# A change to a kernel

A Trainium2 kernel in raw Bass. Each change is traced through the code before it is run; then its result is given, and at the end why.

## The inputs

The reference program's inputs, by name, type and shape:

~~~text
L0_attn_hidden_states: float32 [4, 1024, 256]
L0_attn_cons_vec: float32 [16]
L0_attn_Wq: float32 [256, 256]
L0_attn_bq: float32 [256]
L0_attn_Wk: float32 [256, 256]
L0_attn_bk: float32 [256]
L0_attn_Wv: float32 [256, 256]
L0_attn_bv: float32 [256]
L0_attn_cg_W: float32 [256, 16]
L0_attn_cg_b: float32 [16]
L0_attn_am_W: float32 [16, 16]
L0_attn_am_b: float32 [16]
L0_attn_ca_Win: float32 [256, 768]
L0_attn_ca_bin: float32 [768]
L0_attn_ca_Wout: float32 [256, 256]
L0_attn_ca_bout: float32 [256]
L0_attn_mc_Win: float32 [256, 768]
L0_attn_mc_bin: float32 [768]
L0_attn_mc_Wout: float32 [256, 256]
L0_attn_mc_bout: float32 [256]
L0_attn_Wo: float32 [256, 256]
L0_attn_bo: float32 [256]
L0_ffn_router_w: float32 [256, 8]
L0_ffn_router_b: float32 [8]
L0_ffn_we_gate: float32 [8, 256, 256]
L0_ffn_we_up: float32 [8, 256, 256]
L0_ffn_we_down: float32 [8, 256, 256]
L1_attn_Wq: float32 [256, 256]
L1_attn_Wk: float32 [256, 256]
L1_attn_Wv: float32 [256, 256]
L1_attn_Wo: float32 [256, 256]
L1_attn_alpha_raw: float32 [1, 16, 1, 1]
L1_attn_beta_raw: float32 [1, 16, 1, 1]
L1_ffn_gate_w: float32 [16, 256]
L1_ffn_Wg: float32 [16, 1024, 256]
L1_ffn_Wu: float32 [16, 1024, 256]
L1_ffn_Wd: float32 [16, 256, 1024]
L1_ffn_Sg: float32 [512, 256]
L1_ffn_Su: float32 [512, 256]
L1_ffn_Sd: float32 [256, 512]
~~~

## The kernel

This version passes the check below. Parts that the changes do not touch are left out, as marked.

~~~python
import concourse.bass as bass
from concourse import mybir
from contextlib import ExitStack
F32 = mybir.dt.float32
BF16 = mybir.dt.bfloat16
I32 = mybir.dt.int32
ALU = mybir.AluOpType
ACT = mybir.ActivationFunctionType
AX = mybir.AxisListType
P = 128
B, T, D = 4, 1024, 256
N = B * T
# ... lines 13 to 16 left out
H16, HD16 = 16, 16
# ... lines 18 to 21 left out
CAUSAL_W = 0.7
# ... lines 23 to 29 left out
        self.sem, self.names, self.n, self.at = sem, list(names), len(names), 0
        self.index = {x: k for k, x in enumerate(self.names)}
    def start(self, eng):
        eng.sem_inc(self.sem, self.n)
    def value(self, i, name, back=0):
        return (i + (1 - back)) * self.n + (self.index[name] + 1)
    def wait(self, eng, i, name, back=0, alone=False):
        eng.wait_ge(self.sem, self.value(i, name, back))
        if alone:
            apart(eng, self.passed)
    def done(self, ins, name):
        self.turn(name)
        return ins.then_inc(self.sem, 1)
# ... lines 43 to 50 left out
        self.sem, self.base = sem, 0
    def wait(self, eng, value):
        eng.wait_ge(self.sem, self.base + value)
    def up(self, ins, by=1):
        return ins.then_inc(self.sem, by)
    def start(self, eng, by):
        eng.sem_inc(self.sem, by)
class Moves:
    def __init__(self, sem, n=1, credit=1):
        self.sem, self.n, self.credit = sem, n, credit
    def start(self, eng):
        eng.sem_inc(self.sem, 16 * self.n)
    def wait(self, eng, i, back=0):
        eng.wait_ge(self.sem, (i + (1 + self.credit - back)) * (16 * self.n))
    def done(self, dma):
        return dma.then_inc(self.sem, 16)
# ... lines 67 to 70 left out
    def sb(self, name, shape, dt=F32):
        return self.ctx.enter_context(self.nc.sbuf_tensor(f"{self.name}_{name}", shape, dt))
# ... lines 73 to 76 left out
    def sem(self, name):
        sem = self.lent["free"].pop(0) if self.lent["free"] else self.kept(name)
        self.sems.append(sem)
        return sem
    def steps(self, name, names):
        return Steps(self.sem(name), names, self.passed)
# ... lines 83 to 108 left out
def fill_identity(nc, pool, ident, made, before=0):
# ... lines 110 to 114 left out
    last = full
# ... lines 116 to 129 left out
def project_hidden(nc, io, scr):
    with ExitStack() as ctx:
        st = Stage(nc, ctx, "proj", scr)
# ... lines 133 to 148 left out
        BANKS = 7
# ... lines 150 to 154 left out
        dve_names = []
# ... lines 156 to 158 left out
        mm = st.steps("mm", jobs)
        act_s = st.steps("act", [x for x in jobs if x[1] in on_act])
        dve_s = st.steps("dve", dve_names)
        emptied = lambda job: act_s if job[1] in on_act else dve_s
        loaded = [st.moves(f"loaded{j}", credit=0, kept=True) for j in range(2)]
        stored = {x: st.moves(f"stored_{x}", n) for x, n in {"q": KD, "k": KD, "v": 2}.items()}
        stored |= {(x, j): st.moves(f"stored_{x}{j}") for x in WHOLE for j in range(2)}
        s_w, s_modps, s_modb = st.sem("weights"), st.sem("modps"), st.sem("modb")
# ... lines 167 to 222 left out
        def _(act):
            act.wait_ge(s_modb, 2)
            act_s.start(act)
            with act.Fori(0, NCH // 2) as i:
                for n, job in enumerate(jobs):
# ... lines 228 to 231 left out
                    if kind == "mod":
                        dve_s.wait(act, i, (1 - j, "q", m), back=1 - j)
                        ins = nc.scalar.activation(mod[:, m, :], bank[n % BANKS][:], ACT.Sigmoid, bias=modb[:, m:m + 1])
                    elif kind in WHOLE:
                        if m == 0:
                            stored[kind, j].wait(act, i, back=1)
                        ins = nc.scalar.activation(whole[kind][j][:, m, :], bank[n % BANKS][:], ACT.Identity,
                                                   bias=bias[kind][:, m:m + 1])
                    else:
                        dve_s.wait(act, i, split_names((1 - j, kind, m), PARTS[kind])[-1], back=1 - j)
                        ins = nc.scalar.activation(full[kind][:, m, :], bank[n % BANKS][:], ACT.Identity,
# ... lines 243 to 283 left out
def quad_attention(nc, scr, name, parts_q, parts_k, v, out):
# ... lines 285 to 291 left out
    with ExitStack() as ctx:
        st = Stage(nc, ctx, name, scr)
        SLOTS, NPROBS, RING = 3, 4, 3
# ... lines 295 to 297 left out
        ident = st.sb("ident", [P, P], BF16)
# ... lines 299 to 310 left out
        s_made, s_set = st.sem("made"), st.sem("set")
# ... lines 312 to 364 left out
        def _(pe):
# ... lines 366 to 369 left out
            def maxima(m, pair):
                g, h, half, x = split(m)
# ... lines 372 to 384 left out
            def scores(u, i):
                g, h, half, t = split(u)
# ... lines 387 to 397 left out
            def values(u):
                g, h, half, t = split(u)
# ... lines 400 to 426 left out
        def _(act):
# ... lines 428 to 438 left out
            for u in range(UNITS):
                g, h, half, t = split(u)
# ... lines 441 to 491 left out
        def _(pool):
            G = nc.gpsimd
# ... lines 494 to 537 left out
def pair_attention(nc, scr, name, q, k, v, out):
# ... lines 539 to 544 left out
    with ExitStack() as ctx:
        st = Stage(nc, ctx, name, scr)
        SLOTS = 3
# ... lines 548 to 550 left out
        ident = st.sb("ident", [P, P], BF16)
# ... lines 552 to 566 left out
        s_made, s_set = st.sem("made"), st.sem("set")
# ... lines 568 to 599 left out
        def _(pe):
            def maxima(m):
                p, g, h, x = unit(m)
                s, t, half = p % SLOTS, h * TT + x // 2, x % 2
# ... lines 604 to 705 left out
        def _(dve):
# ... lines 707 to 716 left out
            def make_shift(g):
# ... lines 718 to 722 left out
                V.tensor_reduce(least[g % 2][:], mx[g % 2][:], AX.X, ALU.max, negate=True).then_inc(s_low, 1)
# ... lines 724 to 748 left out
        def _(pool):
            G = nc.gpsimd
            fill_identity(nc, pool, ident[:], s_made)
            def norm(g):
# ... lines 753 to 756 left out
                G.tensor_tensor(res[g % 2][:], got[:], inv[:], ALU.mult).then_inc(s_res, 1)
            for u in range(UNITS):
                g, t = u // KT, u % KT
                pool.wait_ge(s_exp, u + 1)
                if t == 1:
                    if g >= 2:
                        pool.wait_ge(s_tot, g - 1)
                    G.tensor_tensor(total[g % 2][:], probs[(u - 1) % NPROBS][:], probs[u % NPROBS][:], ALU.add).then_inc(s_add, 1)
                elif t:
                    pool.wait_ge(s_add, g * (KT - 1) + t - 1)
                    G.tensor_tensor(total[g % 2][:], total[g % 2][:], probs[u % NPROBS][:], ALU.add).then_inc(s_add, 1)
# ... lines 768 to 770 left out
def mix_and_project(nc, io, scr):
    with ExitStack() as ctx:
        st = Stage(nc, ctx, "mix", scr)
# ... lines 774 to 783 left out
        BANKS = 8
# ... lines 785 to 787 left out
        dve_names = []
        for j, kind, m in jobs:
            dve_names += [(j, kind, m)] * (kind in ("mix", "v"))
        mm = st.steps("mm", jobs)
        act_s = st.steps("act", [x for x in jobs if x[1] != "v"])
        dve_s = st.steps("dve", dve_names)
        emptied = lambda job: dve_s if job[1] == "v" else act_s
        loaded = [st.moves(f"loaded{j}", 2, credit=0, kept=True) for j in range(2)]
        stored = {"v": st.moves("stored_v"), "mix": st.moves("stored_mix", 1)}
        stored |= {(x, j): st.moves(f"stored_{x}{j}") for x in WHOLE for j in range(2)}
        s_w, s_b = st.sem("weights"), st.sem("bias")
# ... lines 799 to 806 left out
        def _(sp):
# ... lines 808 to 810 left out
            with sp.Fori(0, B) as i:
                for j in range(2):
                    here = slice(j * CH, (j + 1) * CH)
                    dve_s.wait(sp, i, (j, "mix", KD - 1), alone=True)
                    stored["mix"].done(sp.dma_start(rows(scr["mixed"][bass.ds(i * D, D), here]), mixed[j][:]))
                    for kind in WHOLE:
                        act_s.wait(sp, i, (j, kind, KD - 1), alone=True)
                        stored[kind, j].done(sp.dma_start(rows(scr[kind + "3"][bass.ds(i * D, D), here]), whole[kind][j][:]))
                    dve_s.wait(sp, i, (j, *LAST), alone=True)
# ... lines 820 to 831 left out
        def _(pe):
            pe.wait_ge(s_w, 16 * len(weights))
# ... lines 834 to 852 left out
        def _(act):
            act.wait_ge(s_b, 1)
            act_s.start(act)
            with act.Fori(0, B) as i:
                for n, job in enumerate(jobs):
# ... lines 858 to 861 left out
                    if kind == "mix":
                        dve_s.wait(act, i, (1 - j, "mix", m), back=1 - j)
                        ins = nc.scalar.activation(share[:, m, :], bank[n % BANKS][:], ACT.Identity, bias=b_scaled[:, m:m + 1], scale=CAUSAL_W)
                    else:
                        if m == 0:
                            stored[kind, j].wait(act, i, back=1)
                        ins = nc.scalar.activation(whole[kind][j][:, m, :], bank[n % BANKS][:], ACT.Identity, bias=bias[kind][:, m:m + 1])
                    act_s.done(ins, job)
        @block.vector
        def _(dve):
            dve.wait_ge(s_w, 16 * len(weights))
# ... lines 873 to 893 left out
def norm_start(nc, dve, dve_s, i, j, y, stats, mv, var, tiles=TT, summed=True):
# ... lines 895 to 898 left out
    for t in range(tiles):
        dve_s.wait(dve, i, (j, "stats", t), alone=True)
# ... lines 901 to 903 left out
def norm_end(nc, dve, dve_s, act_s, i, j, y, mv, std, inv, out, tiles=TT):
# ... lines 905 to 910 left out
def meta_output(nc, io, scr):
    with ExitStack() as ctx:
        st = Stage(nc, ctx, "close", scr)
        w = {x: st.sb("w_" + x, [P, KD, D]) for x in ("mix", "out")}
        b_mix, b_scaled, b_out = st.sb("b_mix", [P, KD]), st.sb("b_scaled", [P, KD]), st.sb("b_out", [P, D])
        ident, wr = st.sb("ident", [P, P]), st.sb("wr", [P, KD, NE8])
# ... lines 917 to 926 left out
        BANKS = 8
# ... lines 928 to 930 left out
        mm = st.steps("mm", jobs)
        act_names, dve_names = [], []
# ... lines 933 to 935 left out
        act_s, dve_s = st.steps("act", act_names), st.steps("dve", dve_names)
        pool_s = st.steps("pool", [(j, t) for j in range(2) for t in range(TT)])
        taken = lambda job: (dve_s, (job[0], "summed", job[2])) if job[1] == "out" else (act_s, job)
        loaded = [st.moves(f"loaded{j}", 3, credit=0, kept=True) for j in range(2)]
        stored = st.moves("stored")
        s_w, s_b, s_made, s_last = st.sem("weights"), st.sem("bias"), st.sem("made"), st.sem("last_router")
# ... lines 942 to 955 left out
        def _(pool):
            fill_identity(nc, pool, ident[:], s_made)
            pool.wait_ge(s_w, 16 * len(weights))
# ... lines 959 to 964 left out
            with pool.Fori(0, B) as i:
                for j in range(2):
                    dve_s.wait(pool, i, (j, "mix", KD - 1), back=1)
                    pool_s.wait(pool, i, (j, TT - 1), back=1)
# ... lines 969 to 975 left out
        def _(pe):
            pe.wait_ge(s_w, 16 * len(weights))
# ... lines 978 to 1010 left out
            act_s.wait(pe, B - 1, (1, "turn", KD - 1))
            s, name = taken(jobs[max(m for m in range(len(jobs)) if m % BANKS == 0)])
            s.wait(pe, B - 1, name)
            route(bank[0], newT[1]).then_inc(s_last, 1)
        @block.scalar
        def _(act):
# ... lines 1017 to 1035 left out
            nc.scalar.activation(scr["logits"][:, N // P:N // P + TT, :], by_expert(bank[0]), ACT.Copy).then_inc(s_last, 1)
        @block.vector
        def _(dve):
            dve.wait_ge(s_w, 16 * len(weights))
# ... lines 1040 to 1042 left out
            with dve.Fori(0, B) as i:
                for j in range(2):
# ... lines 1045 to 1050 left out
                    for t in range(TT):
                        mm.wait(dve, i, (j, "out", t))
                        pool_s.wait(dve, i, (j, t))
# ... lines 1054 to 1064 left out
def routed_experts(nc, io, scr):
    E, W = NE8, 2 * D
    NONE = 3e38
    G8 = 8
    with ExitStack() as ctx:
        st = Stage(nc, ctx, "top2", scr)
        wgu, wd = st.sb("wgu", [P, KD, E, W]), st.sb("wd", [P, KD, E, D])
        br, ident = st.sb("br", [P, E]), st.sb("ident", [P, P])
        full = lambda n, dt=F32: st.sb(n, [P, NT32, E], dt)
        each = lambda n, dt=F32: st.sb(n, [P, 2, NT32], dt)
# ... lines 1075 to 1106 left out
        s_in, s_w, s_made, c_ = st.sem("in"), st.sem("weights"), st.sem("made"), st.sem("chain")
# ... lines 1108 to 1116 left out
        def _(sp):
            load_all(sp, [(br[:], io["L0_ffn_router_b"].partition_broadcast(P))], s_in)
            for e in range(E):
                sp.dma_start(wgu[:, :, e, 0:D], rows(io["L0_ffn_we_gate"][e])).then_inc(s_w, 16)
                sp.dma_start(wgu[:, :, e, D:W], rows(io["L0_ffn_we_up"][e])).then_inc(s_w, 16)
                sp.dma_start(wd[:, :, e, :], rows(io["L0_ffn_we_down"][e])).then_inc(s_w, 16)
# ... lines 1123 to 1126 left out
        def _(pool):
            G = nc.gpsimd
# ... lines 1129 to 1131 left out
            G.memset(ones[:], 1.0).then_inc(s_made, 1)
            G.memset(below[:], 1.0).then_inc(s_made, 1)
            pool.wait_ge(s_made, 5)
            G.affine_select(out=below[:], in_=below[:], compare_op=ALU.is_gt, fill=0.0, base=0, pattern=[[1, P]], channel_multiplier=-1).then_inc(s_made, 1)
# ... lines 1136 to 1159 left out
        def _(pe):
# ... lines 1161 to 1166 left out
            nc.tensor.matmul(total, ones[:], run[1][:, NT32 - 1, :], start=False, stop=True, skip_group_check=True).then_inc(s_pre, 1)
# ... lines 1168 to 1205 left out
            pe.wait_ge(s_w, 16 * 3 * E)
# ... lines 1207 to 1223 left out
        def _(act):
            act.wait_ge(s_diff, 1)
            nc.scalar.activation(ex[:], diff[:], ACT.Exp).then_inc(s_ex, 1)
            def x_out(i):
# ... lines 1228 to 1230 left out
                nc.scalar.activation(xT[i % 2][:].rearrange("p k n -> p (k n)"), xps[i % 2][:, 0:D], ACT.Copy).then_inc(s_xT, 1)
# ... lines 1232 to 1236 left out
            def h_out(i):
# ... lines 1238 to 1240 left out
                nc.scalar.activation(hT[i % 2][:].rearrange("p k n -> p (k n)"), hps[:, 0:D], ACT.Copy).then_inc(s_hT, 1)
# ... lines 1242 to 1250 left out
        def _(dve):
            V, tt = nc.vector, nc.vector.tensor_tensor
            n = [0]
            def step(ins):
                n[0] += 1
                ins.then_inc(c_, 1)
# ... lines 1257 to 1341 left out
def add_routed(nc, io, scr):
    with ExitStack() as ctx:
        st = Stage(nc, ctx, "blend", scr)
        ident, shares = st.sb("ident", [P, P]), st.sb("shares", [P, 2, NT32])
# ... lines 1346 to 1352 left out
        dve_names, act_names = [], []
# ... lines 1354 to 1356 left out
        mm, act_s, dve_s = st.steps("mm", jobs), st.steps("act", act_names), st.steps("dve", dve_names)
        loaded = [st.moves(f"loaded{j}", 3) for j in range(2)]
        stored, storedT = st.moves("stored"), st.moves("storedT")
        s_in, s_made = st.sem("in"), st.sem("made")
# ... lines 1361 to 1425 left out
HH = 2
HP = H16 // HH
C64 = 64
NC64 = T // C64
SUB = 16
# ... lines 1431 to 1434 left out
def memory_projections(nc, io, scr):
    with ExitStack() as ctx:
        st = Stage(nc, ctx, "mproj", scr)
        wq, wkv = st.sb("wq", [P, KD, D]), st.sb("wkv", [P, KD, 2 * D])
        ident = st.sb("ident", [P, P])
# ... lines 1440 to 1458 left out
        mm = st.steps("mm", jobs)
# ... lines 1460 to 1468 left out
        dve_names = []
# ... lines 1470 to 1476 left out
        act_s, dve_s = st.steps("act", act_names), st.steps("dve", dve_names)
        pool_s = st.steps("pool", [("far", n) for n in range(len(far))] + [(x, i) for i in range(SUB - 1, 0, -1) for x in ("share", "rows")])
        PARTS = ((0, 0, HP), (1, 0, HP // 2), (1, HP // 2, HP))
        loaded = st.moves("loaded", credit=0, kept=True)
        stored = {x: st.moves("stored_" + x, HH if x in ("v", "s") else 1) for x in ("q", "v", "kT", "s")}
        s_w, s_made, s_alpha = st.sem("weights"), st.sem("made"), st.sem("alpha")
# ... lines 1483 to 1486 left out
        def _(sp):
# ... lines 1488 to 1490 left out
            with sp.Fori(0, N // GROUP) as g:
# ... lines 1492 to 1498 left out
                act_s.wait(sp, g, ("kT", HH - 1, QUADS - 1))
                stored["kT"].done(sp.dma_start(rows(scr["kT"])[:, :, group], laid[:]))
                dve_s.wait(sp, g, ("rows", 1, 1))
                pool_s.wait(sp, g, ("rows", 1))
# ... lines 1503 to 1523 left out
        def _(pool):
            fill_identity(nc, pool, ident[:], s_made)
            pool_s.start(pool)
            with pool.Fori(0, N // GROUP) as g:
# ... lines 1528 to 1536 left out
                for i in range(SUB - 1, 0, -1):
                    pool_s.done(share(nc.gpsimd, other[0], i, PARTS[2]), ("share", i))
                    pool_s.wait(pool, g, ("share", i))
                    pool_s.done(add(nc.gpsimd, other[0], i, PARTS[2]), ("rows", i))
                    pool_s.wait(pool, g, ("rows", i))
        @block.tensor
        def _(pe):
            pe.wait_ge(s_w, 16 * len(weights))
# ... lines 1545 to 1570 left out
        def _(act):
            act.wait_ge(s_w, 16 * len(weights))
            nc.scalar.activation(minus_alpha[:], minus_alpha[:], ACT.Sigmoid).then_inc(s_alpha, 1)
            act_s.start(act)
            with act.Fori(0, N // GROUP) as g:
                for job in jobs:
# ... lines 1577 to 1592 left out
                    else:
                        if (m, c) == (0, 0):
                            stored["kT"].wait(act, g, back=1)
# ... lines 1596 to 1601 left out
        def _(dve):
# ... lines 1603 to 1608 left out
            with dve.Fori(0, N // GROUP) as g:
                for c in range(QUADS):
# ... lines 1611 to 1619 left out
                    if c == 0:
                        mm.wait(dve, g, ("kT", HH - 1, QUADS - 1), back=1)
                        act_s.wait(dve, g, "copy", back=1)
                    for t in range(TT):
                        dve_s.done(tt(k[:, :, c * TT + t, :].rearrange("p a (h d) -> p a h d", d=HD16),
                                      bank[2 + t][:, 0:D].rearrange("p (a h d) -> p a h d", a=HH, d=HD16),
                                      inv[:, t * H16:(t + 1) * H16].rearrange("p (a h) -> p a h", a=HH).unsqueeze(3).broadcast_to([P, HH, HP, HD16]),
                                      ALU.mult), ("k", t, c))
                dve_s.wait(dve, g, ("k", TT - 1, QUADS - 1))
                def total(products, i, hp):
                    return nc.vector.tensor_reduce(A[:, hp, i, :, 0:i], by_token(products, i), AX.X, ALU.add)
                for n, (f, e) in enumerate(zip(far, near)):
# ... lines 1632 to 1635 left out
                    pool_s.wait(dve, g, ("far", n))
# ... lines 1637 to 1641 left out
                for hp in range(HH):
                    dve_s.done(tt(A[:, hp], A[:, hp], minus_alpha[:, hp * HP:(hp + 1) * HP].unsqueeze(1).unsqueeze(3)
                                  .broadcast_to([P, SUB, HP, SUB]), ALU.mult), ("scaled", hp))
# ... lines 1645 to 1654 left out
def fill_blocks(nc, pool, blocks, made, before):
    G = nc.gpsimd
    G.memset(blocks, 1.0).then_inc(made, 1)
    pool.wait_ge(made, before + 1)
    G.affine_select(out=blocks, in_=blocks, compare_op=ALU.is_ge, fill=0.0, base=0, pattern=[[-HD16, HP]], channel_multiplier=1).then_inc(made, 1)
    pool.wait_ge(made, before + 2)
    G.affine_select(out=blocks, in_=blocks, compare_op=ALU.is_ge, fill=0.0, base=HD16 - 1, pattern=[[HD16, HP]], channel_multiplier=-1).then_inc(made, 1)
def memory_steps(nc, io, scr):
    SPC = C64 // SUB
    W = 32
    with ExitStack() as ctx:
        st = Stage(nc, ctx, "steps", scr)
        two = lambda n, s: [st.sb(f"{n}{j}", s) for j in range(2)]
        kT = two("kT", [P, HH, B, C64])
        v, s_ = two("v", [P, SPC, D]), two("s", [P, SPC, D])
        raw, gates = st.sb("raw", [P, HH]), st.sb("gates", [P, HH])
        beta, beta_row = st.sb("beta", [P, H16]), st.sb("beta_row", [P, D])
# ... lines 1672 to 1693 stand in the diff
        block = st.block()
        @block.sync
        def _(sp):
            load_all(sp, [(raw[:], column(io["m_alpha16"])), (beta[:], io["m_beta"].partition_broadcast(P))], s_w)
# ... lines 1698 to 1703 stand in the diff
                    for to, src in ((v, "v4"), (s_, "s4")):
                        loaded[j].done(sp.dma_start(to[j][W * b:W * b + SUB], scr[src][toks, :].rearrange("(s r) n -> r s n", r=SUB)))
                for half in range(HH):
                    loaded[j].done(sp.dma_start(kT[j][:, half], scr["kT"][half * P:(half + 1) * P, :]
                                                .rearrange("p (b t) -> p b t", b=B)[:, :, bass.ds(c * C64, C64)]))
            with sp.Fori(0, NC64 // 2) as i:
                for j in range(2):
# ... lines 1711 to 1719 stand in the diff
        def _(pool):
            fill_blocks(nc, pool, blocks[:], s_made, 0)
            pool.wait_ge(s_gate, 3)
            nc.gpsimd.tensor_scalar(beta_row[:].rearrange("p (h d) -> p h d", d=HD16), beta[:].unsqueeze(2).broadcast_to([P, H16, HD16]),
                                    2.0, None, ALU.mult).then_inc(s_gate, 1)
            pool.wait_ge(s_gate, 4)
            pool_s.start(pool)
            with pool.Fori(0, NC64 // 2) as i:
                for j in range(2):
                    loaded[j].wait(pool, i)
                    pool_s.done(nc.gpsimd.tensor_tensor(v[j][:], v[j][:], beta_row[:].unsqueeze(1).broadcast_to([P, SPC, D]), ALU.mult), f"v{j}")
        @block.scalar
        def _(act):
            act.wait_ge(s_w, 32)
            nc.scalar.activation(gates[:], raw[:], ACT.Sigmoid).then_inc(s_gate, 1)
            nc.scalar.activation(beta[:], beta[:], ACT.Sigmoid).then_inc(s_gate, 1)
            act.wait_ge(s_gate, 3)
            act_s.start(act)
            with act.Fori(0, NC64 // 2) as i:
                for j in range(2):
                    loaded[j].wait(act, i)
# ... lines 1741 to 1758 stand in the diff
                    if u == 0:
                        act_s.wait(pe, i, f"kT{j}")
                    dve_s.wait(pe, i, (jb, ub, "N", 0), back)
                    mm.done(from_memories(i, j, u, 0), (j, u, "Y", 0))
                    dve_s.wait(pe, i, (jb, ub, "U", 1), back)
                    mm.done(to_memories(jb, ub, 1), (j, u, "N", 1))
                    dve_s.wait(pe, i, (j, u, "U", 0))
                    mm.done(to_memories(j, u, 0), (j, u, "N", 0))
# ... lines 1767 to 1769 left out
        def _(dve):
            V = nc.vector
            for a in (*v, *s_, *U, *Nb):
                last = V.memset(a[:], 0.0)
            last.then_inc(s_zero, 1)
            dve.wait_ge(s_gate, 1)
            V.tensor_scalar(gates[:], gates[:], -0.5, None, ALU.mult).then_inc(s_gate, 1)
            dve.wait_ge(s_made, 3)
            V.tensor_copy(mask[:], blocks[:].unsqueeze(2).broadcast_to([P, HP, HD16])).then_inc(s_made, 1)
            dve.wait_ge(s_made, 4)
            dve.wait_ge(s_zero, 1)
            dve_s.start(dve)
            masks = mask[:].rearrange("p h d -> p (h d)").unsqueeze(1).broadcast_to([P, B, HP * HD16])
            def make_U(i, j, u, half):
                mm.wait(dve, i, (j, u, "Y", half))
                for b in range(B):
# ... lines 1786 to 1809 stand in the diff
    MEM_W = 0.1
    SCALE = float(HD16) ** -0.5
    NEG = -3e38
    PAIRS = H16 // 2
    with ExitStack() as ctx:
        st = Stage(nc, ctx, "chunk", scr)
# ... lines 1816 to 1831 stand in the diff
        mx, sums, rec = (two(n, [P, H16]) for n in ("mx", "sums", "rec"))
        probsT = two("probsT", [P, PAIRS, P])
        ctxT = two("ctxT", [P, HH, P])
        y, new = st.sb("y", [P, J, D]), st.sb("new", [P, J, D])
        newT = each("newT", [P, KD, P])
        stats, mv = st.sb("stats", [P, J, 6]), st.sb("mv", [P, J, 2])
        var, std, inv = st.sb("var", [P, J]), st.sb("std", [P, J]), st.sb("inv", [P, J])
# ... lines 1839 to 1843 left out
        memps = st.ps("mem_turned", [P, 2, HH, P])
        def order(first, later):
            names = []
            for j in range(J + 1):
                names += [(j, x) for x in first] * (j < J) + [(j - 1, x) for x in later] * (j > 0)
            return names
        alone = lambda x: [(j, x) for j in range(J)]
        pe_order = order(["scores", "mem"], []) + order(["turn"], ["ctx", "out"]) + alone("newT")
        act_order = order(["mem"], ["probs"]) + order(["probsT"], ["ctxT"]) + [(0, "sqrt")] + alone("newT")
# ... lines 1853 to 1859 stand in the diff
        s_w, s_made, s_zero = st.sem("weights"), st.sem("made"), st.sem("zero")
        block = st.block()
        @block.sync
        def _(sp):
            load_all(sp, [(wo[:], rows(io["m_WoT"]))], s_w)
            sp.wait_ge(s_zero, 1)
            for s in loaded:
                s.start(sp)
            with sp.Fori(0, B) as b:
                with sp.Fori(0, T // P // J) as ii:
                    i = b * (T // P // J) + ii
                    for j in range(J):
                        toks = bass.ds((J * i + j) * P, P)
                        dve_s.wait(sp, i, (0, "summed", j), back=1)
# ... lines 1874 to 1881 stand in the diff
                                              scr["v4"][bass.ds((J * i + j) * P + c * C64, C64), :]
                                              .rearrange("t (r a d) -> a t r d", a=2, d=HD16)[a]))
                        assert len(moves) == NL
                        for dst, src in moves:
                            loaded[j].done(sp.dma_start(dst, src))
        @block.gpsimd
        def _(pool):
            fill_identity(nc, pool, ident[:], s_made)
            G = nc.gpsimd
            fill_blocks(nc, pool, blocks[:], s_made, 2)
            G.memset(causal[:], 0.0).then_inc(s_made, 1)
            for c in range(2):
                pool.wait_ge(s_made, 6 + c)
# ... lines 1895 to 1902 stand in the diff
                    loaded[j].wait(pool, i)
                    mm.wait(pool, i, ((j - 2) % J, "scores"), back=(j < 2))
                    for c in range(2):
                        for h in range(HH):
# ... lines 1907 to 1922 stand in the diff
                    o, back = (j - 1) % J, j == 0
                    if step == "scores":
                        pool_s.wait(pe, i, (j, "kexp"))
                        dve_s.wait(pe, i, (o, "s1"), back)
                        for c in range(2):
                            for h in range(HH):
                                last = nc.tensor.matmul(scores[c * C64:(c + 1) * C64, h * HP:(h + 1) * HP, :].rearrange("p h k -> p (h k)"),
# ... lines 1930 to 1940 stand in the diff
                        for r in range(PAIRS):
                            last = nc.tensor.transpose(turned[:, r, :], normed[j][:, 2 * r:2 * r + 2, :].rearrange("p a k -> p (a k)"), ident[:])
                    if step == "ctx":
                        act_s.wait(pe, i, (o, "ctxT") if j else (j, "probsT"))
                        for c in range(2):
                            toks = slice(c * C64, (c + 1) * C64)
                            for h in range(HH):
                                nc.tensor.matmul(ctxps[h][:, toks], mturn[j][:, c, h, :], qT[j][:, h, toks], start=True, stop=False)
# ... lines 1949 to 1951 left out
                    if step == "out":
# ... lines 1953 to 1955 left out
                        else:
                            act_s.wait(pe, i, (J - 1, "newT"), back=1)
                        for kd in range(KD):
                            last = nc.tensor.matmul(outps, ctxT[j][:, kd, :], wo[:, kd, :], start=(kd == 0), stop=(kd == KD - 1))
                    if step == "newT":
# ... lines 1961 to 1963 left out
                        for m in range(KD):
                            last = nc.tensor.transpose(newps[:, m, :], new[:, j, m * P:(m + 1) * P], ident[:])
                    mm.done(last, (j, step))
        @block.scalar
        def _(act):
            act_s.start(act)
            stored.start(act)
            storedT.start(act)
            with act.Fori(0, N // P // J) as i:
# ... lines 1973 to 1979 stand in the diff
                    if step == "probsT":
                        mm.wait(act, i, (j, "turn"))
                        ins = nc.scalar.activation(probsT[j][:], turned[:], ACT.Copy)
                    if step == "ctxT":
                        mm.wait(act, i, (j, "ctx"))
                        for h in range(HH):
                            ins = nc.scalar.activation(ctxT[j][:, h, :], ctxps[h][:], ACT.Copy)
                    if step == "sqrt":
                        dve_s.wait(act, i, (0, "eps"))
                        ins = nc.scalar.activation(std[:], var[:], ACT.Sqrt)
                    if step == "newT":
                        mm.wait(act, i, (j, "newT"))
                        storedT.wait(act, i, back=1)
                        ins = nc.scalar.activation(newT[j][:], newps, ACT.Copy)
                    act_s.done(ins, (j, step))
                    if step == "newT":
                        act_s.wait(act, i, (j, "newT"))
                        toks = bass.ds((J * i + j) * P, P)
                        storedT.done(act.dma_start(rows(scr["x3T"])[:, :, toks], newT[j][:]))
                stored.done(act.dma_start(scr["x3"][bass.ts(i, J * P), :].rearrange("(t p) n -> p t n", p=P), new[:]))
            stored.wait(act, N // P // J - 1)
            storedT.wait(act, N // P // J - 1)
        @block.vector
        def _(dve):
            V = nc.vector
            for j in range(J):
# ... lines 2006 to 2012 stand in the diff
                for j, step in order(first, later):
                    o2, back2 = (j - 2) % J, j < 2
                    if step == "s1":
                        mm.wait(dve, i, (j, "scores"))
                        ins = V.tensor_tensor(s1[j][:], scores[:], causal[:].unsqueeze(1).broadcast_to([P, H16, C64]), ALU.add)
                    if step == "mx":
                        dve_s.wait(dve, i, (j, "s1"))
                        ins = V.tensor_reduce(mx[j][:], s1[j][:], AX.X, ALU.max)
                    if step == "s2":
                        dve_s.wait(dve, i, (j, "mx"))
                        act_s.wait(dve, i, (o2, "probs"), back2)
                        ins = V.tensor_tensor(s2[j][:], s1[j][:], heads(mx[j]), ALU.subtract)
                    if step == "sums":
                        act_s.wait(dve, i, (j, "probs"))
                        ins = V.tensor_reduce(sums[j][:], probs[j][:], AX.X, ALU.add)
                    if step == "rec":
                        dve_s.wait(dve, i, (j, "sums"))
                        ins = V.reciprocal(rec[j][:], sums[j][:])
                    if step == "normed":
                        dve_s.wait(dve, i, (j, "rec"))
                        mm.wait(dve, i, (j, "turn"), back=1)
                        ins = V.tensor_tensor(normed[j][:], probs[j][:], heads(rec[j]), ALU.mult)
                    dve_s.done(ins, (j, step))
                for j in range(J):
# ... lines 2037 to 2039 left out
                norm_start(nc, dve, dve_s, i, 0, y, stats, mv, var, J)
                stored.wait(dve, i, back=1)
                mm.wait(dve, i, (J - 1, "newT"), back=1)
                norm_end(nc, dve, dve_s, act_s, i, 0, y, mv, std, inv, new, J)
# ... lines 2044 to 2049 left out
def shared_expert_and_choice(nc, io, scr):
    F = NT * NE
    VALS = 5
    FT = FS // P
# ... lines 2054 to 2057 left out
    with ExitStack() as ctx:
        st = Stage(nc, ctx, "choose", scr)
# ... lines 2060 to 2086 left out
        two = lambda n, s: [st.sb(f"{n}{j}", s) for j in range(2)]
        gel, up, h, down = two("gelu", [P, CH]), two("up", [P, CH]), st.sb("h", [P, FT, CH]), two("down", [P, D])
        bank = {k: [st.ps(f"{k}{j}", [P, CH]) for j in range(2)] for k in ("g", "u", "d")}
        mm, act_s = st.steps("mm_shared", JOBS), st.steps("act_shared", JOBS)
        pool_s = st.steps("pool_shared", [("h", f) for f in range(FT)] + [("y", t) for t in range(TT)])
        loaded, stored = st.moves("loaded_x"), st.moves("stored_y")
        s_w, s_xT, s_router = st.sem("weights"), st.sem("loaded_xT"), st.sem("router")
        two_before = lambda kind, m, n: ((kind, (m - 2) % n), m < 2)
        c_ = st.sem("chain")
        s_st, s_made, s_mm, s_ex = st.sem("stored"), st.sem("made"), st.sem("mm"), st.sem("ex")
# ... lines 2097 to 2100 left out
        def _(sp):
# ... lines 2102 to 2106 left out
            with sp.Fori(0, NCH) as i:
                by_tile = lambda a: a[bass.ts(i, CH), :].rearrange("(t p) n -> p t n", p=P)
                pool_s.wait(sp, i, ("y", TT - 1), back=1)
                loaded.done(sp.dma_start(x[:], by_tile(scr["x3"])))
                pool_s.wait(sp, i, ("y", TT - 1))
# ... lines 2112 to 2118 left out
        def _(pool):
            G = nc.gpsimd
            G.memset(ones[:], 1.0).then_inc(s_made, 1)
            G.memset(below[:], 1.0).then_inc(s_made, 1)
            pool.wait_ge(s_made, 2)
            G.affine_select(out=below[:], in_=below[:], compare_op=ALU.is_gt, fill=0.0, base=0, pattern=[[1, P]], channel_multiplier=-1).then_inc(s_made, 1)
            G.iota(cols[:], pattern=[[1, P]], base=0, channel_multiplier=0, allow_small_or_imprecise_dtypes=True).then_inc(s_made, 1)
            G.iota(tile_no[:], pattern=[[1, NT], [0, NE]], base=0, channel_multiplier=0, allow_small_or_imprecise_dtypes=True).then_inc(s_made, 1)
            G.iota(tok_no[:], pattern=[[0, 1]], base=0, channel_multiplier=1, allow_small_or_imprecise_dtypes=True).then_inc(s_made, 1)
# ... lines 2128 to 2141 left out
        def _(act):
            act.wait_ge(s_router, 1)
            nc.scalar.activation(lg[:], cnt[:], ACT.Copy).then_inc(s_router, 1)
# ... lines 2145 to 2147 left out
            with act.Fori(0, NCH) as i:
                for kind, m in JOBS:
                    mm.wait(act, i, (kind, m))
                    (_, b), back = two_before(kind, m, FT if kind != "d" else TT)
                    if kind != "u":
                        pool_s.wait(act, i, ("h" if kind == "g" else "y", b), back)
# ... lines 2154 to 2158 left out
        def _(pe):
# ... lines 2160 to 2162 left out
            def shared(i, jobs):
                for kind, m in jobs:
                    name, back = two_before(kind, m, FT if kind != "d" else TT)
                    act_s.wait(pe, i, name, back)
                    if (kind, m) == ("d", 0):
                        pool_s.wait(pe, i, ("h", FT - 1))
# ... lines 2169 to 2182 left out
            pe.wait_ge(s_w, 16 * 3)
# ... lines 2184 to 2203 left out
            for t in range(NT):
                shared(NCH - 1, JOBS[t // 2:t // 2 + 1] if t % 2 == 0 else [])
                pe.wait_ge(s_hot, t + 1)
                for e in range(NE):
                    last = nc.tensor.matmul(slots[:, e, :], hot[t % 2][:, e, :], B_[:, t, e, :], start=(t == 0 and e == 0), stop=(t == NT - 1),
                                            skip_group_check=True)
                last.then_inc(s_used, 1)
        @block.vector
        def _(dve):
            V, tt = nc.vector, nc.vector.tensor_tensor
            n = [0]
            def step(ins):
                n[0] += 1
                ins.then_inc(c_, 1)
# ... lines 2218 to 2221 left out
            V.tensor_reduce(top[:], lg[:], AX.X, ALU.max).then_inc(s_red, 1)
# ... lines 2223 to 2230 left out
            with dve.Fori(0, BITS) as b:
# ... lines 2232 to 2236 left out
                V.tensor_reduce(count[:], cnt[:].rearrange("p t e -> p e t"), AX.X, ALU.add).then_inc(s_cnt, 1)
# ... lines 2238 to 2297 left out
def chosen_experts(nc, io, scr):
    FT = FE // P
    with ExitStack() as ctx:
        st = Stage(nc, ctx, "expert", scr)
# ... lines 2302 to 2304 left out
        ident = st.sb("ident", [P, P])
# ... lines 2306 to 2321 left out
        mm = st.steps("mm", jobs)
        act_s = st.steps("act", [x for x in jobs if x[1] in ("g", "turn")])
        dve_s = st.steps("dve", [x for x in jobs if x[1] in ("u", "d")])
# ... lines 2325 to 2330 left out
        s_in, s_made = st.sem("in"), st.sem("made")
# ... lines 2332 to 2347 left out
        def _(pool):
            G = nc.gpsimd
# ... lines 2350 to 2354 left out
            def gather(i, j):
# ... lines 2356 to 2358 left out
                for a in range(CT):
                    picked.wait(pool, i, (j, a), alone=True)
                    gathered[j].done(G.indirect_dma_start(out=xg[j][:, a, :], out_offset=None, in_=scr["x3"],
                                                          in_offset=bass.IndirectOffsetOnAxis(ap=idx[j][a][:], axis=0)))
            def scatter(i, j):
                dve_s.wait(pool, i, (j, "d", CT - 1), alone=True)
# ... lines 2365 to 2441 left out
        st = Stage(nc, ctx, "final", scr)
# ... lines 2443 to 2446 left out
        dve_s = st.steps("dve", [x for j in range(2) for x in norm_names(j)])
        act_s = st.steps("act", [(j, "sqrt") for j in range(2)])
        loaded = [st.moves(f"loaded{j}") for j in range(2)]
        stored = [st.moves(f"stored{j}") for j in range(2)]
# ... lines 2451 to 2482 left out
def build(nc, io):
    def d(name, shape, dt=F32):
        return nc.dram_tensor("scratch_" + name, shape, dt, kind="Internal").ap()
    by_head, by_feature, by_token = (B * D, T), (D, N), (N, D)
    scr = {n + "_part": d(n + "_part", (c, *by_head), BF16) for n, c in (("q", 3), ("k", 3))}
    scr |= {n: d(n, by_head) for n in ("q2", "k2", "q3", "k3", "ctx1", "ctx2", "ctx3", "mixed")}
    scr |= {"v1": d("v1", (N, H16 * 32))}
    scr |= {"y2": d("y2", (2 * N + NTILES * P, D)), "shares": d("shares", (P, 2, NT32))}
# ... lines 2491 to 2497 stand in the diff
    passed = ctx.enter_context(nc.semaphore("passed"))
    scr |= {"passed": passed, "lent": {"free": [], "resting": []}}
    scr["logits"] = ctx.enter_context(nc.sbuf_tensor("router_logits", [P, NT32 + TT, NE8], F32))
    project_hidden(nc, io, scr)
    quad_attention(nc, scr, "modulated", scr["q_part"], scr["k_part"], scr["v1"], scr["ctx1"])
# ... lines 2503 to 2514 left out
def kernel(**inputs):
# ... lines 2516 to 2541 left out
    return r.results[0]["out"].reshape(B, T, D)
~~~

## The check

Each version is built for the chip and then run in the instruction-level simulator with its race detector on. The run must end, and the outputs must be finite and agree with the reference within bounds. A version can fail by a data race, a semaphore race, a deadlock, NaN or inf, wrong values, a read of memory that it has not written, or a refusal by the build. The simulator fills memory that was never written with NaN and refuses most reads of bytes that still belong to an earlier tile.

## Change 1, to the kernel above

~~~diff
--- before.py
+++ after.py
@@ -1672,22 +1672,20 @@
         blocks = st.sb("blocks", [P, HP])
         mask = st.sb("mask", [P, HP, HD16])
         Nb = two("N", [P, B, HP * HD16])
-        masked = two("masked", [P, B, HP * HD16])
         U = two("U", [P, B, HP * HD16])
-        snap = two("snap", [P, B, HH, HD16])
+        snap = two("snap", [P, HH, B, HP * HD16])
         yps = [st.ps(f"yps{j}", [P, HP * HD16]) for j in range(HH)]
         nps = [st.ps(f"nps{j}", [P, B, HP * HD16]) for j in range(HH)]
-        s_w, s_made, s_gate, s_zero = st.sem("raw"), st.sem("made"), st.sem("gates"), st.sem("zeroed")
+        s_w, s_made, s_gate, s_zero, s_clear = (st.sem(n) for n in ("raw", "made", "gates", "zeroed", "memories_cleared"))
         steps = [(j, u) for j in range(2) for u in range(SPC)]
         before = lambda j, u: (steps[steps.index((j, u)) - 1], (j, u) == (0, 0))
         mm = st.steps("mm", [(*s, x, h) for s in steps for x, h in (("Y", 0), ("N", 1), ("N", 0), ("Y", 1))])
         dve_names = []
         for s in steps:
-            dve_names += [(*s, "U", 0), (*s, "masked", 1), (*s, "N", 1)] + [("snap", s[0])] * (s[1] == 0)
-            dve_names += [(*s, "masked", 0), (*s, "N", 0), (*s, "U", 1)]
+            dve_names += [(*s, "U", 0), (*s, "N", 1), (*s, "N", 0), (*s, "U", 1)]
         dve_s = st.steps("dve", dve_names)
         pool_s = st.steps("pool", ["v0", "v1"])
-        act_s = st.steps("act", ["kT0", "kT1"])
+        act_s = st.steps("act", [x for j in range(2) for x in (f"kT{j}", ("snap", j, 0), ("snap", j, 1))])
         ROWS, KEYS = 2 * B, HH
         loaded = [st.moves(f"loaded{j}", ROWS + KEYS) for j in range(2)]
         stored = [st.moves(f"stored{j}") for j in range(2)]
@@ -1698,6 +1696,7 @@
             for s in (*stored, *loaded):
                 s.start(sp)
             sp.wait_ge(s_zero, 1)
+            sp.wait_ge(s_clear, 1)
             def load(c, j):
                 for b in range(B):
                     toks = bass.ds(c * C64 + b * T, C64)
@@ -1711,9 +1710,9 @@
                     mm.wait(sp, i, (1 - j, 0, "N", 1), back=1 - j)
                     load(2 * i + j, j)
                 for j in range(2):
-                    dve_s.wait(sp, i, ("snap", j))
+                    act_s.wait(sp, i, ("snap", j, 1), alone=True)
                     stored[j].done(sp.dma_start(scr["M"][bass.ds(2 * i + j, 1)].rearrange("c p n -> (c p) n"),
-                                                snap[j][:].rearrange("p b h d -> p (b h d)")))
+                                                snap[j][:].rearrange("p h b n -> p (h b n)")))
             for s in stored:
                 s.wait(sp, NC64 // 2 - 1)
         @block.gpsimd
@@ -1741,18 +1740,26 @@
                     for half in range(HH):
                         last = nc.scalar.mul(kT[j][:, half], kT[j][:, half], gates[:, half:half + 1])
                     act_s.done(last, f"kT{j}")
+                    stored[j].wait(act, i, back=1)
+                    dve_s.wait(act, i, (1 - j, SPC - 1, "N", 0), back=1 - j)
+                    act_s.done(nc.scalar.activation(snap[j][:, 0], Nb[0][:], ACT.Copy), ("snap", j, 0))
+                    dve_s.wait(act, i, (j, 0, "N", 1))
+                    act_s.done(nc.scalar.activation(snap[j][:, 1], Nb[1][:], ACT.Copy), ("snap", j, 1))
         @block.tensor
         def _(pe):
-            mm.start(pe)
             pe.wait_ge(s_zero, 1)
             def from_memories(i, j, u, half):
                 for b in range(B):
                     last = nc.tensor.matmul(yps[half][W * b:W * b + SUB, :], kT[j][:, half, b, u * SUB:(u + 1) * SUB], Nb[half][:, b, :],
                                             start=True, stop=True)
                 return last
-            def to_memories(j, u, half):
+            def to_memories(j, u, half, start=False):
                 return nc.tensor.matmul(nps[half][:].rearrange("p b n -> p (b n)"), s_[j][:, u, half * P:(half + 1) * P],
-                                        U[half][:].rearrange("p b n -> p (b n)"), start=True, stop=True)
+                                        U[half][:].rearrange("p b n -> p (b n)"), start=start, stop=True, skip_group_check=True)
+            for half in range(HH):
+                last = to_memories(0, 0, half, start=True)
+            last.then_inc(s_clear, 1)
+            mm.start(pe)
             with pe.Fori(0, NC64 // 2) as i:
                 for j, u in steps:
                     (jb, ub), back = before(j, u)
@@ -1786,24 +1793,18 @@
                     r = slice(W * b, W * b + SUB)
                     last = V.tensor_tensor(U[half][r, b, :], yps[half][r, :], v[j][r, u, half * P:(half + 1) * P], ALU.add)
                 dve_s.done(last, (j, u, "U", half))
-            def add_to_memories(i, j, u, half):
+            def own_blocks(i, j, u, half):
                 mm.wait(dve, i, (j, u, "N", half))
-                dve_s.done(V.tensor_tensor(masked[half][:], nps[half][:], masks, ALU.mult), (j, u, "masked", half))
-                dve_s.wait(dve, i, (j, u, "masked", half))
-                dve_s.done(V.tensor_tensor(Nb[half][:], Nb[half][:], masked[half][:], ALU.add), (j, u, "N", half))
+                if u == int(half == 0):
+                    act_s.wait(dve, i, ("snap", j, half))
+                dve_s.done(V.tensor_tensor(Nb[half][:], nps[half][:], masks, ALU.mult), (j, u, "N", half))
             with dve.Fori(0, NC64 // 2) as i:
                 for j, u in steps:
                     if u == 0:
                         pool_s.wait(dve, i, f"v{j}")
                     make_U(i, j, u, 0)
-                    add_to_memories(i, j, u, 1)
-                    if u == 0:
-                        dve_s.wait(dve, i, (j, u, "N", 1))
-                        stored[j].wait(dve, i, back=1)
-                        for half in range(HH):
-                            last = V.tensor_reduce(snap[j][:, :, half, :], Nb[half][:].rearrange("p b (h d) -> p b d h", d=HD16), AX.X, ALU.add)
-                        dve_s.done(last, ("snap", j))
-                    add_to_memories(i, j, u, 0)
+                    own_blocks(i, j, u, 1)
+                    own_blocks(i, j, u, 0)
                     make_U(i, j, u, 1)
 def chunk_attention(nc, io, scr):
     J = 4
@@ -1816,16 +1817,14 @@
         wo = st.sb("wo", [P, KD, D])
         ident = st.sb("ident", [P, P])
         blocks = st.sb("blocks", [P, HP])
-        blocksm = st.sb("blocksm", [P, HP])
         causal = st.sb("causal", [P, C64])
         two = lambda n, s: [st.sb(f"{n}{j}", s) for j in range(2)] * (J // 2)
         each = lambda n, s: [st.sb(f"{n}{j}", s) for j in range(J)]
         qT, kT = each("qT", [P, HH, P]), each("kT", [P, HH, P])
-        mem = each("mem", [P, 2, HH, HD16])
+        mem = each("mem", [P, 2, HH, P])
         val = [[st.sb(f"val{j}{c}", [P, PAIRS, 32]) for c in range(2)] for j in range(J)]
         x = each("x", [P, D])
         kexp = two("kexp", [P, 2, HH, HP, C64])
-        mexp = two("mexp", [P, 2, HH, HP, HD16])
         mturn = each("mturn", [P, 2, HH, P])
         s1, s2, probs = (two(n, [P, H16, C64]) for n in ("s1", "s2", "probs"))
         normed = each("pnorm", [P, H16, C64])
@@ -1853,7 +1852,7 @@
         first, later = ("s1", "mx", "s2"), ("sums", "rec", "normed")
         mm, act_s = st.steps("mm", pe_order), st.steps("act", act_order)
         dve_s = st.steps("dve", order(first, later) + [(0, "summed", j) for j in range(J)] + norm_names(0, J))
-        pool_s = st.steps("pool", order(["kexp", "mexp"], []))
+        pool_s = st.steps("pool", order(["kexp"], []))
         NL = 5 + 4
         loaded = [st.moves(f"loaded{j}", NL, credit=1) for j in range(J)]
         stored, storedT = st.moves("stored"), st.moves("storedT", J)
@@ -1874,8 +1873,8 @@
                         moves = [(qT[j][:], rows(scr["q4T"])[:, :, toks]), (kT[j][:], rows(scr["kT"])[:, :, toks]), (x[j][:], scr["x2"][toks, :])]
                         for c in range(2):
                             moves.append((mem[j][:, c], scr["M"].rearrange("c p n -> (c p) n")
-                                          [bass.ds((2 * J * ii + (2 * j + c)) * P, P), bass.ds(b * (HH * HD16), HH * HD16)]
-                                          .rearrange("p (h d) -> p h d", h=HH)))
+                                          [bass.ds((2 * J * ii + (2 * j + c)) * P, P), :]
+                                          .rearrange("p (h n) -> p h n", h=HH)[:, :, bass.ds(b * P, P)]))
                         for c in range(2):
                             for a in range(2):
                                 moves.append((val[j][c][a * C64:(a + 1) * C64, :, a * HD16:(a + 1) * HD16],
@@ -1895,8 +1894,6 @@
                 half = causal[c * C64:(c + 1) * C64, :]
                 G.affine_select(out=half, in_=half, compare_op=ALU.is_ge, fill=NEG, base=0, pattern=[[-1, C64]], channel_multiplier=1).then_inc(s_made, 1)
             pool.wait_ge(s_made, 8)
-            G.tensor_scalar(blocksm[:], blocks[:], MEM_W, None, ALU.mult).then_inc(s_made, 1)
-            pool.wait_ge(s_made, 9)
             pool_s.start(pool)
             with pool.Fori(0, N // P // J) as i:
                 for j in range(J):
@@ -1907,16 +1904,10 @@
                             ins = G.tensor_tensor(kexp[j][:, c, h], kT[j][:, h, c * C64:(c + 1) * C64].unsqueeze(1).broadcast_to([P, HP, C64]),
                                                   blocks[:].unsqueeze(2).broadcast_to([P, HP, C64]), ALU.mult)
                     pool_s.done(ins, (j, "kexp"))
-                    mm.wait(pool, i, ((j - 2) % J, "mem"), back=(j < 2))
-                    for c in range(2):
-                        for h in range(HH):
-                            ins = G.tensor_tensor(mexp[j][:, c, h], mem[j][:, c, h, :].unsqueeze(1).broadcast_to([P, HP, HD16]),
-                                                  blocksm[:].unsqueeze(2).broadcast_to([P, HP, HD16]), ALU.mult)
-                    pool_s.done(ins, (j, "mexp"))
         @block.tensor
         def _(pe):
             pe.wait_ge(s_w, 16)
-            pe.wait_ge(s_made, 9)
+            pe.wait_ge(s_made, 8)
             mm.start(pe)
             with pe.Fori(0, N // P // J) as i:
                 for j, step in pe_order:
@@ -1930,11 +1921,10 @@
                                                         qT[j][:, h, c * C64:(c + 1) * C64], kexp[j][:, c, h].rearrange("p h k -> p (h k)"),
                                                         start=True, stop=True)
                     if step == "mem":
-                        pool_s.wait(pe, i, (j, "mexp"))
                         act_s.wait(pe, i, (o, "mem"), back)
                         for c in range(2):
                             for h in range(HH):
-                                last = nc.tensor.transpose(memps[:, c, h, :], mexp[j][:, c, h].rearrange("p h d -> p (h d)"), ident[:])
+                                last = nc.tensor.transpose(memps[:, c, h, :], mem[j][:, c, h, :], ident[:])
                     if step == "turn":
                         dve_s.wait(pe, i, (j, "normed"))
                         act_s.wait(pe, i, (o, "probsT"), back)
@@ -1973,7 +1963,7 @@
                 for j, step in act_order:
                     if step == "mem":
                         mm.wait(act, i, (j, "mem"))
-                        ins = nc.scalar.activation(mturn[j][:], memps[:], ACT.Copy)
+                        ins = nc.scalar.activation(mturn[j][:], memps[:], ACT.Copy, scale=MEM_W)
                     if step == "probs":
                         dve_s.wait(act, i, (j, "s2"))
                         ins = nc.scalar.activation(probs[j][:], s2[j][:], ACT.Exp, scale=SCALE)
@@ -2006,7 +1996,7 @@
                 for c in range(2):
                     ins = V.memset(val[j][c][:], 0.0)
             ins.then_inc(s_zero, 1)
-            dve.wait_ge(s_made, 9)
+            dve.wait_ge(s_made, 8)
             dve_s.start(dve)
             heads = lambda a: a[:].unsqueeze(2).broadcast_to([P, H16, C64])
             with dve.Fori(0, N // P // J) as i:
@@ -2491,7 +2481,7 @@
     scr |= {n: d(n, by_feature) for n in ("x2T", "x3T", "q4T")}
     scr |= {n: d(n, by_token) for n in ("x1", "x2", "x3", "v2", "v3", "v4", "s4", "acc")}
     scr |= {n: d(n, by_feature) for n in ("kT",)}
-    scr |= {"M": d("M", (NC64, P, B * HH * HD16))}
+    scr |= {"M": d("M", (NC64, P, HH * B * P))}
     scr |= {"turned": d("turned", (4 * CH,)), "sums": d("sums", (4 * CH,))}
     scr |= {"idx": d("idx", (P, NE, CT), I32), "wts": d("wts", (P, NE, CT))}
     ctx = ExitStack()
~~~

### Trace

1. The diff in order.
   - memory_steps: `masked` goes. `snap` grows to [P, HH, B, 128]. Semaphore `s_clear` is new. The DVE step list loses "masked" and "snap". The ACT list gains ("snap", j, 0) and ("snap", j, 1).
   - sync: waits for `s_clear` before loading. The store of `snap[j]` waits for ACT instead of DVE.
   - scalar: two copies of `Nb[0]` and `Nb[1]` into `snap[j]`.
   - tensor: `to_memories` uses start=False in the loop, after one start=True matmul per half; `mm.start` moves after them.
   - vector: `add_to_memories` becomes `own_blocks`, which writes `Nb[half]` from `nps[half]` times the mask.
   - chunk_attention: `blocksm` and `mexp` go. `mem` becomes [P, 2, HH, P] and is loaded per batch. PE transposes `mem` directly. `scale=MEM_W` moves to the ACT copy. `s_made` thresholds go from 9 to 8.
   - build: `M` becomes (NC64, P, HH*B*P).

2. Does the PSUM accumulation start clean? `to_memories(0, 0, half, start=True)` writes [128, 512] fp32, 2048 bytes, one whole bank, over all four quadrants. By the Trainium skill's page on PSUM, this clears the written bits of that bank on those quadrants, overwrites, and sets the bits. Its inputs `s_[0]` and `U[half]` were memset to 0.0, and PE waits `s_zero` first. The bank then holds zeros with bits set, and later start=False matmuls add. Nothing else is shown writing `nps`.

3. Can the load overwrite `s_[0]` while the clearing matmul reads it? SP has `sp.wait_ge(s_clear, 1)`, and `last.then_inc(s_clear, 1)` sits on the second matmul. The TensorE page states that matmuls complete in program order, so both reads are over. The first loop trip also reads `s_[1][:, 3]` with a zero `U[1]`, and the load of j=1 waits for mm (0, 0, "N", 1). That closes it.

4. Does PE write `nps` while DVE reads it? PE's (j, u, "N", 1) follows `dve_s.wait(pe, i, (jb, ub, "U", 1), back)`, and "U", 1 is the last DVE step of the previous u, after both "N" reads. PE's (j, u, "N", 0) waits for (j, u, "U", 0), which comes later still. The bank is free both times.

5. Numbers for the step counters. DVE has four names per step and eight steps, n = 32; (0,0,"U",0) is index 0 and (0,0,"N",1) is index 1. ACT has n = 6: kT0 index 0, ("snap",0,0) index 1, ("snap",0,1) index 2. `value` with back=0 and i=0 gives n + index + 1.

6. ACT, first trip, j=0. After the start the counter is 6, and kT0 makes it 7. `stored[0].wait(act, 0, back=1)` asks 16 * (0 + 2 - 1) = 16, given by `s.start(sp)`. `dve_s.wait(act, 0, (1, 3, "N", 0), back=1)` asks a value of at most 32, given by `dve_s.start(dve)`, which DVE issues after `dve.wait_ge(s_zero, 1)`. The copy of the zeroed `Nb[0]` runs and the counter reaches 8. Then `dve_s.wait(act, i, (j, 0, "N", 1))` asks 32 + 1 + 1 = 34, so ACT stands there until DVE finishes its second step.

7. DVE, first trip, (0, 0). `make_U(i, 0, 0, 0)` needs PE's "Y", 0, which needs kT0 at 7 and the start values. It runs and the DVE counter becomes 33. Next is `own_blocks(i, 0, 0, 1)`. PE has (0,0,"N",1) ready, since its wait on (1,3,"U",1) with back is met by the start value.

8. Which snapshot does `own_blocks` wait for? The line is `if u == int(half == 0):`. For half=1, `int(half == 0)` is 0, so with u=0 the condition is true. DVE then executes `act_s.wait(dve, i, ("snap", j, half))` for ("snap", 0, 1), value 6 + 2 + 1 = 9. The ACT counter is 8, and the increment to 9 belongs to the copy of `Nb[1]`, behind ACT's wait for 34.

9. Can 34 arrive otherwise? The increment from 33 to 34 is on the `V.tensor_tensor(Nb[half][:], nps[half][:], masks, ALU.mult)` line that follows DVE's wait. `act_s` is incremented only by ACT steps and its start, `dve_s` only by DVE steps and its start. DVE waits for ACT's 9 and ACT waits for DVE's 34. The cycle closes on the first trip, whatever the timing.

10. What of half 0? The condition holds at u=1. ("snap", j, 0) reads `Nb[0]` as left by (1-j, 3, "N", 0), and the first overwrite is (j, 0, "N", 0) at u=0, with no wait for that copy ahead of it. This would be an unordered read and write, but the first such write lies behind the blocked wait of step 8, so it is never reached.

11. The rest of the stage. SP's store waits for ("snap", j, 1), so it would stall too. In size, `snap` adds 7 KiB over two buffers and `masked` gives back 4 KiB, so net growth is 3 KiB.

12. chunk_attention. Is `mem[j]` loaded before PE's transpose, now that the wait on "mexp" is gone? `pe_order` puts (j, "scores") before (j, "mem"); scores waits for (j, "kexp"), and Pool runs `loaded[j].wait(pool, i)` before that step. The reload waits for (0, "summed", j), a later DVE step. The row of `M` is (h, b, n), 1024 values, and `.rearrange("p (h n) -> p h n", h=HH)[:, :, bass.ds(b * P, P)]` takes batch b's 128 of 512 per half. The off-block zeros come from the mask in `own_blocks`, and 0.1 is applied once. `s_made` without the `blocksm` increment ends at 8, which matches the new waits.

13. Weighing. The cycle of steps 8 and 9 is certain on every schedule and comes in the first trip of the memory_steps loop. The missing order of step 10 lies behind it. The clearing, the PSUM accumulation and the chunk stage hold as far as printed. The forecast is a deadlock between the vector and scalar queues over `("snap", 0, 1)` and `(0, 0, "N", 1)`.

Verdict before the run: it deadlocks (chance of passing: 2 in 100).

### Result

The version deadlocked.

~~~text
DeadlockException: Deadlock detected!
simulate(): machine quiescent with 27 timeline(s) still parked — deadlock:
  core 0 I-25829: parked on SemWait { wait: SyncWait { sync_type: semaphore, id: 121, ant_name: Some("modulated_load0"), wait_mode: sem_ge_reg, wait_value: None, wait_reg: Some("SP_tmp_25826") }, receive_overhead_ns: 0 }
  core 0 I-25869: parked on SemWait { wait: SyncWait { sync_type: semaphore, id: 122, ant_name: Some("modulated_load1"), wait_mode: sem_ge_reg, wait_value: None, wait_reg: Some("Pool_tmp_25866") }, receive_overhead_ns: 35 }
  core 0 I-25909: parked on SemWait { wait: SyncWait { sync_type: semaphore, id: 119, ant_name: Some("modulated_const1"), wait_mode: sem_ge_reg, wait_value: None, wait_reg: Some("Activation_tmp_25906") }, receive_overhead_ns: 8 }
  core 0 I-25964: parked on SemWait { wait: SyncWait { sync_type: semaphore, id: 119, ant_name: Some("modulated_const1"), wait_mode: sem_ge_reg, wait_value: None, wait_reg: Some("PE_tmp_25961") }, receive_overhead_ns: 29 }
[cut]
~~~

## Trying a fix

Steps 8 and 9 found it. The cut message shows SP, Pool, Activation and PE parked; Activation and PE share id 119, likely `dve_s` on a lent semaphore. Step 10's missing order has the same source: `int(half == 0)` swaps the halves. Each wait belongs at `u == half`.

~~~diff
--- before.py
+++ after.py
@@ -1796,5 +1796,5 @@
             def own_blocks(i, j, u, half):
                 mm.wait(dve, i, (j, u, "N", half))
-                if u == int(half == 0):
+                if u == half:
                     act_s.wait(dve, i, ("snap", j, half))
                 dve_s.done(V.tensor_tensor(Nb[half][:], nps[half][:], masks, ALU.mult), (j, u, "N", half))
~~~

Half 0 now waits at u=0, just before (j, 0, "N", 0) overwrites what ("snap", j, 0) reads. Half 1 waits at u=1, after ACT's awaited 34 has arrived, and before (j, 1, "N", 1) overwrites `Nb[1]`. Counts and space stay as in the change. What remains is a fault hidden behind the deadlock: the accumulated `nps` or the wider `M`. Both trace clean as printed, so passing is likely. Chance of passing: 88 in 100.

The patched version passed the check.

The pass confirms that `if u == half:` cures the deadlock, with each wait before the overwrite it guards and none added; no part of the change is given up. It was not run on a chip. Tying id 119 to `dve_s` guesses at left-out lines. "Step 10's missing order" is false of the failing version: DVE's wait for ACT's 9, ahead of the `Nb[0]` write, also covers the copy counted at 8.

## Why change 1 failed

The deciding rule comes from the code: each queue runs in order, so two waits whose awaited increments each sit behind the other can never be met. Before the change no cross-engine wait was needed between the snapshot's reads of `Nb` and the updates of `Nb`: both `V.tensor_reduce` reads sat on the vector queue itself, between the update of `Nb[1]` and that of `Nb[0]`.

A chip would hang too: the Trainium skill's page on debugging hangs lists unsatisfiable semaphore waits as a cause (not run).

The trace in hindsight. The forecast was right. Steps 8 and 9 decided it, with values 9 and 34 that recount correctly. The result confirms a deadlock but does not name the two steps. Step 10 overstates: the misplaced wait for 9 stands ahead of the first overwrite of `Nb[0]`, and ACT reaches 9 only after the 8 of the copy of `Nb[0]`, so that copy would be covered. The order would be missing if the half 1 wait were moved and the half 0 wait left at u = 1; the patched version moves both. Step 13 repeats the same error in "The missing order of step 10". The pass supports steps 2 to 4 and 12 in the simulator only. Printed lines bear out that `(0, "summed", j)` follows the transposes of `mem`: it comes after "sums" in the DVE step list, "sums" waits for ACT's "probs", and in `act_order` that step stands behind ACT's wait for PE's "mem".

To carry over. When a copy of a buffer moves to another engine and is taken between two updates, evaluate the guard of the overwriting wait for each half: it must stand after every update that the copying queue waits for up to that copy, and before the next overwrite.
